# A change to a kernel

A Trainium2 kernel in raw Bass. Each change is traced through the code before it is run; then its result is given, and at the end why.

## The inputs

The reference program's inputs, by name, type and shape:

~~~text
x: float32 [2, 1024, 256]
ctx_1024: float32 [2, 154, 256]
fside_Bx16xSxS2_0: float32 [2, 16, 1024, 154]
mask_Bx16xSxS2_bk1: bool [2, 16, 1024, 154]
L0_attn_W_to: float32 [128, 256]
L0_attn_log_decay: float32 [64]
L0_attn_frequencies: float32 [64]
L0_attn_W_from: float32 [256, 128]
L0_attn_ln1_g: float32 [256]
L0_attn_ln1_b: float32 [256]
L0_attn_ln3_g: float32 [256]
L0_attn_ln3_b: float32 [256]
L0_attn_W_ffn1: float32 [1024, 256]
L0_attn_b_ffn1: float32 [1024]
L0_attn_W_ffn2: float32 [256, 1024]
L0_attn_b_ffn2: float32 [256]
L0_xattn_Wq: float32 [256, 256]
L0_xattn_bq: float32 [256]
L0_xattn_Wk: float32 [256, 256]
L0_xattn_bk: float32 [256]
L0_xattn_Wv: float32 [256, 256]
L0_xattn_bv: float32 [256]
L0_xattn_Wo: float32 [256, 256]
L0_xattn_bo: float32 [256]
L0_ffn_w1: float32 [1024, 256]
L0_ffn_conv_w: float32 [1024, 1, 3]
L0_ffn_conv_b: float32 [1024]
L0_ffn_w2: float32 [256, 1024]
L1_attn_Q: float32 [64, 256, 16]
L1_attn_K: float32 [64, 256, 16]
L1_attn_V: float32 [64, 256, 16]
L1_attn_W: float32 [256, 64, 16]
L1_xattn_q_weights: float32 [256, 16, 64]
L1_xattn_k_weights: float32 [256, 16, 64]
L1_xattn_v_weights: float32 [256, 16, 64]
L1_xattn_g_weights: float32 [256, 16, 64]
L1_xattn_g_bias: float32 [16, 64]
L1_xattn_o_weights: float32 [16, 64, 256]
L1_xattn_o_bias: float32 [256]
L1_ffn_w_gate: float32 [768, 256]
L1_ffn_w_up: float32 [768, 256]
L1_ffn_w_down: float32 [256, 768]
~~~

## The kernel

This version passes the check below. Parts that the changes do not touch are left out, as marked.

~~~python
from contextlib import ExitStack
import numpy as np
import concourse.bass as bass
from concourse import mybir
F32 = mybir.dt.float32
F32R = mybir.dt.float32r
BF16 = mybir.dt.bfloat16
U8 = mybir.dt.uint8
ALU = mybir.AluOpType
ACT = mybir.ActivationFunctionType
AX = mybir.AxisListType
P = 128
B, S, D = 2, 1024, 256
N = B * S
NT = N // P
BT = S // P
# ... lines 17 to 22 left out
EC = 8
# ... lines 24 to 40 left out
        self.eng, self.sem, self.met = eng, signal, {}
    def wait_ge(self, name, value):
        if value > self.met.get(name, 0):
            self.met[name] = value
            self.eng.wait_ge(self.sem(name), value)
class Order:
    def __init__(self):
        self.steps, self.number, self.count = [], {}, {}
    def add(self, *steps):
        for step in steps:
            kind = step[0]
            self.count[kind] = self.count.get(kind, 0) + 1
            self.number[step] = self.count[kind]
            self.steps.append(step)
    def at(self, *step):
        return self.number[step]
# ... lines 57 to 67 left out
def weave(first, second, lead=0, spare=0, heavy=1, cost=1.0):
    n, m = len(first), len(second)
    spent = lambda j: min(j, heavy) * cost + max(0, j - heavy)
    i = j = 0
    while i < n or j < m:
        if j >= m or (i < n and (i - lead) * spent(m) <= spent(j) * (n - spare - lead)):
            yield first[i]
            i += 1
        else:
            yield second[j]
            j += 1
class Kernel:
    pass
def rows(x, n=P):
    return bass.AP(x.tensor, x.offset, [[0, n], [1, x.shape[-1]]])
def lane_of(L, T):
    return {0: T % LANES, 1: T // BT, 2: T // BT, 3: 2 + T // BT, 4: T % WIDE, 5: T % LANES, 6: 0, 7: T % LANES}[L]
def turn_room(k, L, T):
    if ("turn", L, T) in k.room:
# ... lines 87 to 93 stand in the diff
    yield ("stats", L, T)
    yield ("aggr", L, T)
    yield ("unit", L, T)
    if L not in (3, 7):
        yield ("turn", L, T)
        yield ("put", L, T)
    if L == 7:
        yield ("store", T)
def norm_vector(e, w, k):
    sem, at = k.sem, k.order.at
    def src(L, T):
        return k.xt(T) if L == 0 else k.r4[:, lane_of(L, T), :]
    def stats(L, T):
        if L:
            w.wait_ge("ln.r", at("r", L, T))
        e.bn_stats(k.st6[:, lane_of(L, T), :], src(L, T)).then_inc(sem("ln.stats"), 1)
    def aggr(L, T):
        w.wait_ge("ln.stats", at("stats", L, T))
        e.bn_aggr(k.mv[:, lane_of(L, T), :], k.st6[:, lane_of(L, T), :]).then_inc(sem("ln.aggr"), 1)
    def unit(L, T):
        lane = lane_of(L, T)
        w.wait_ge("ln.rstd", at("aggr", L, T))
        if L in (0, 1):
# ... lines 117 to 119 left out
        dst = k.xs4[:, lane, :] if L in (0, 1, 7) else k.xt(T)
        e.tensor_scalar(dst, src(L, T), k.mv[:, lane, 0:1], k.rstd[:, lane, 1:2], ALU.subtract, ALU.mult).then_inc(sem("ln.unit"), 1)
    return {"stats": stats, "aggr": aggr, "unit": unit}
def norm_pool(e, w, k):
    sem, at = k.sem, k.order.at
    def aggr(L, T):
        rs = k.rstd[:, lane_of(L, T), :]
        w.wait_ge("ln.aggr", at("aggr", L, T))
        e.tensor_scalar(rs[:, 0:1], k.mv[:, lane_of(L, T), 1:2], 1e-5, None, ALU.add).then_inc(sem("ln.eps"), 1)
        w.wait_ge("ln.eps", at("aggr", L, T))
        e.tensor_tensor(rs[:, 1:2], rs[:, 0:1], k.neghalf[:, :], ALU.pow).then_inc(sem("ln.rstd"), 1)
    return {"aggr": aggr}
def norm_tensor(e, w, k):
    sem, at = k.sem, k.order.at
    def turn(L, T):
        lane = lane_of(L, T)
        w.wait_ge("ln.unit", at("unit", L, T))
# ... lines 137 to 144 left out
def norm_scalar(e, w, k):
    sem, at = k.sem, k.order.at
    def put(L, T):
        bank, half = turn_room(k, L, T)[0], net_half(L, T)
        w.wait_ge("ln.turn", at("turn", L, BT + T % BT if L in (1, 2) else T))
        if L in (0, 1):
            g = 4 * L
            for c in range(DC):
                m = e.activation(k.XT[:, c, T * P:(T + 1) * P], k.PS[:, bank, half + c * P:half + (c + 1) * P], ACT.Identity,
                                 scale=k.lnc[:, g + c:g + c + 1], bias=k.lnc[:, g + 2 + c:g + 3 + c])
        else:
            m = e.copy(k.XT[:, :, T * P:(T + 1) * P], k.PS[:, bank, half:half + D].rearrange("p (c q) -> p c q", c=DC))
        m.then_inc(sem("ln.put"), 1)
    return {"put": put}
def flips_tensor(e, w, k):
    sem = k.sem
    def flip(n):
        kind, srcs, dst, bank, by = k.flips[n]
# ... lines 163 to 178 left out
        if kind in ("qk", "v"):
            w.wait_ge("load." + kind, 32 if kind == "qk" else 16)
            w.wait_ge("t1.hb", EC * NT // 4)
            w.wait_ge("t1.tap", vector_chunk(NT // 4, 0))
            w.wait_ge("t1.xqT", NT // 2)
# ... lines 184 to 187 left out
        if ("flip", n) in k.room:
            w.wait_ge(*k.room["flip", n][1:])
        else:
            for name in ("scalar", "vector"):
                w.wait_ge("flip." + name, k.flip_free[n][name])
        ps, rows_, width = flip_space(k, n)
        idn = k.identb if kind in ("w1i", "w2i") else k.ident
        for q, x in enumerate(srcs):
            m = e.transpose(ps[0:width, q * rows_:(q + 1) * rows_], x, idn[0:rows_, 0:rows_])
        m.then_inc(sem("flip.turn"), 1)
    return {"flip": flip}
def flip_space(k, n):
    kind, srcs, dst, bank, by = k.flips[n]
    bank = k.room.get(("flip", n), (bank,))[0]
    return k.PS[:, bank, :] if srcs[0].dtype == F32 else k.PS[:, bank, :].bitcast(BF16), srcs[0].shape[0], srcs[0].shape[1]
def flip_source(k, n):
    kind, srcs, dst, bank, by = k.flips[n]
    ps, rows_, width = flip_space(k, n)
    src = ps[0:width, 0:len(srcs) * rows_]
    return dst, src.rearrange("p (h v) -> p h v", v=16) if kind in ("x0q", "x0k") else src
def flips_scalar(e, w, k):
    sem, at = k.sem, k.order.at
    def flip(n):
        if k.flips[n][4] != "scalar":
            return
        dst, src = flip_source(k, n)
        w.wait_ge("flip.turn", at("flip", n))
        if k.flips[n][0] == "x0q":
            e.mul(dst, src, 0.25).then_inc(sem("flip.scalar"), 1)
        else:
            e.copy(dst, src).then_inc(sem("flip.scalar"), 1)
    return {"flip": flip}
def flips_vector(e, w, k):
    sem, at = k.sem, k.order.at
    def flip(n):
        if k.flips[n][4] != "vector":
            return
        dst, src = flip_source(k, n)
        w.wait_ge("flip.turn", at("flip", n))
        e.tensor_copy(dst, src).then_inc(sem("flip.vector"), 1)
    return {"flip": flip}
def opening_tiles(k, sb, sc):
# ... lines 230 to 245 left out
    k.wj = sb("wj", [P, EC * D], scope=sc)
# ... lines 247 to 252 left out
    k.wr = [sb("t1", [P, EC * D], scope=sc), sb("t2", [P, DC * EC * P], scope=sc)]
    k.wi = [sb("t1i", [P, EC * D], BF16, scope=sc), sb("t2i", [P, DC * EC * P], BF16, scope=sc)]
def opening_order(k):
    o = k.order
    k.flip_of("spectral", [k.wt[:, 0:P], k.wt[:, P:D]], k.wtT[:, :, :].rearrange("p c f -> p (c f)"), 6, "vector")
    k.flip_of("spectral", [k.wf[:, c, :] for c in range(2)], k.wfT[:, :], 5, "vector")
    o.add(("open",))
    o.add(("flip", 0), ("flip", 1))
# ... lines 261 to 267 left out
def opening_sync(e, w, k):
    sem, a = k.sem, k.a
    def open_():
# ... lines 271 to 279 left out
        e.dma_start(k.wr[0][:, :].rearrange("p (c d) -> p c d", c=EC), a["L0_ffn_w1"].rearrange("(c p) d -> p c d", p=P)).then_inc(sem("load.ternary"), 16)
# ... lines 281 to 283 left out
def opening_scalar(e, w, k):
    sem, a = k.sem, k.a
    def open_():
        e.dma_start(k.b2r[:, :], rows(a["L0_attn_b_ffn2"])).then_inc(sem("load.spectral"), 16)
        for n, name in enumerate(("ln1_g", "ln1_b", "ln3_g", "ln3_b")):
            e.dma_start(k.lnc[:, 2 * n:2 * n + 2], a["L0_attn_" + name].rearrange("(c p) -> p c", p=P)).then_inc(sem("load.spectral"), 16)
        e.dma_start(k.b1c[:, :], a["L0_attn_b_ffn1"].rearrange("(c p) -> p c", p=P)).then_inc(sem("load.spectral"), 16)
        for b in range(B):
            for n, name in enumerate(("log_decay", "frequencies")):
# ... lines 293 to 296 left out
        for n, name in enumerate(("bq", "bk")):
# ... lines 298 to 311 left out
def opening_vector(e, w, k):
    sem = k.sem
# ... lines 314 to 348 left out
    def coefficients():
# ... lines 350 to 352 left out
        for dst, col in ((first[:, :, :, 0], 8), (first[:, :, :, 3], 8), (second[:, :, :, 0], 12), (second[:, :, :, 3], 7)):
            e.tensor_scalar(dst, dst, k.par[:, col:col + 1], None, ALU.add)
    return {"open": open_, "spectrum": spectrum, "coefficients": coefficients}
def opening_pool(e, w, k):
    sem = k.sem
# ... lines 358 to 376 left out
    sem = k.sem
# ... lines 378 to 385 left out
def recurrence_order(k):
    o = k.order
    for d in range(DC):
        for h in range(2):
            k.flip_of("ffn", [k.w1[:, c, d * P:(d + 1) * P] for c in range(4 * h, 4 * h + 4)], k.W1T[:, d, h * 512:(h + 1) * 512], 3 + h, "scalar")
    for n, j in enumerate(range(0, 8, 2)):
        k.flip_of("ffn", [k.w2[:, c, q * P:(q + 1) * P] for q in (j, j + 1) for c in range(2)],
                  k.W2T[:, j:j + 2, :].rearrange("p q d -> p (q d)"), 1 + n % 2, "scalar")
    first = list(range(2, len(k.flips)))
    for b in range(B):
        k.flip_of("context", [k.cm[:, b, c * P:(c + 1) * P] for c in range(DC)], k.ctxT[:, :, b * S2:b * S2 + P], 6 + b, "scalar")
# ... lines 397 to 436 left out
    for n, T in enumerate(k.near_tiles):
        needs["n.query", T] = [("put", 2, T)] + ([("r", 3, k.near_tiles[n - 2])] if n > 1 else [])
# ... lines 439 to 463 left out
        self.o, self.needs, self.steps = o, needs, iter(steps)
        self.take()
    def take(self):
        self.left, self.step = next(self.steps, (0, None))
    def offer(self, passed):
        while self.step and all(s in self.o.number for s in self.needs.get(self.step, ())):
# ... lines 470 to 477 left out
def network_chain(t):
    pair = [b * BT + t for b in range(B)]
    def norm(L, gap):
        for kind, wait in (("r", gap), ("stats", 0), ("aggr", 0), ("unit", 5), ("turn", 0), ("put", 0)):
# ... lines 482 to 491 left out
def recurrence_vector(e, w, k):
    sem, at = k.sem, k.order.at
    def tern_scale():
        w.wait_ge("aside", 1)
        e.tensor_scalar(k.wsc[:, 2:4], k.PS[:, 0, 0:2], 1.0 / (D * EC * P), 1e-5, ALU.mult, ALU.max).then_inc(sem("tern.factor"), 1)
# ... lines 497 to 517 left out
    def r(L, T):
# ... lines 519 to 521 left out
        else:
            w.wait_ge("net.down", at("down", 1, t))
            w.wait_ge("net.bias", at("down", b, t))
        e.scalar_tensor_tensor(k.r4[:, b, :], k.PS[:, 0, b * D:(b + 1) * D], 0.1, k.xt(T), ALU.mult, ALU.add).then_inc(sem("ln.r"), 1)
    return {"tern_scale": tern_scale, "tern_inverse": tern_inverse, "rec": rec, "carry": carry, "r12": r}
def recurrence_tensor(e, w, k):
    sem, at = k.sem, k.order.at
# ... lines 529 to 537 left out
    def from_(b, t):
        w.wait_ge("rec.out", t + 1)
        if t:
            w.wait_ge("ln.put", at("put", 2, BT + t - 1))
        e.matmul(k.PS[:, 0, b * D:(b + 1) * D], k.zs[:, b, :], k.wfT[:, :], start=True, stop=True).then_inc(sem("net.from"), 1)
    def up(t, j):
        for b in range(B):
            w.wait_ge("ln.put", at("put", 1, b * BT + t))
# ... lines 546 to 556 left out
def recurrence_scalar(e, w, k):
    sem, at = k.sem, k.order.at
# ... lines 559 to 570 left out
    def tern_round():
        w.wait_ge("tern.factor", 2)
        for n in range(2):
            e.activation(k.wr[n][:, :], k.wr[n][:, :], ACT.Identity, scale=k.wsc[:, 4 + n:5 + n], bias=k.magic[:, 0:1]).then_inc(sem("tern.scalar"), 1)
    def tern_int():
        for n in range(2):
            w.wait_ge("tern.clip", n + 1)
            e.activation(k.wi[n][:, :], k.wr[n][:, :], ACT.Identity, bias=k.magic[:, 1:2]).then_inc(sem("tern.scalar"), 1)
    def up(t, j):
# ... lines 580 to 582 left out
        e.activation(k.hT[:, j, :, :].rearrange("p b q -> p (b q)"), k.PS[:, j % 2, 0:B * P], ACT.Gelu, bias=k.b1c[:, j:j + 1]).then_inc(sem("net.gelu"), 1)
# ... lines 584 to 593 left out
def recurrence_pool(e, w, k):
    sem, at = k.sem, k.order.at
# ... lines 596 to 605 left out
    def r(L, T):
        if L == 1:
            w.wait_ge("ln.r", at("r", L, T))
            e.tensor_tensor(k.xt(T), k.xt(T), k.r4[:, T // BT, :], ALU.add).then_inc(sem("net.added"), 1)
    def down(b, t):
        w.wait_ge("net.added", at("down", b, t))
        e.tensor_tensor(k.xt(b * BT + t), k.xt(b * BT + t), k.b2s[:, :], ALU.add).then_inc(sem("net.bias"), 1)
# ... lines 613 to 640 left out
def near_sums(T):
    yield 24, ("n.mix", T)
    yield 8, ("n.spread", T)
# ... lines 644 to 647 left out
    yield 1, ("stats", 3, T)
    yield 1, ("aggr", 3, T)
    yield 5, ("unit", 3, T)
def near_tensor(e, w, k):
    sem, at, PS = k.sem, k.order.at, k.PS
    def key(m):
        w.wait_ge("flip.scalar", k.x0flipped)
# ... lines 655 to 664 left out
    def query(T):
        n = at("n.query", T)
        w.wait_ge("ln.put", at("put", 2, T))
# ... lines 668 to 674 left out
    def score(T, part):
        n, b = at("n.query", T), T // BT
# ... lines 677 to 692 left out
    def turned(T):
        n, b = at("n.query", T), T // BT
# ... lines 695 to 705 left out
    def mix(T):
        n, b = at("n.query", T), T // BT
# ... lines 708 to 717 left out
    def spread(T):
# ... lines 719 to 722 left out
        y.then_inc(sem("n.spread"), 1)
# ... lines 724 to 735 left out
    return {"n.key": key, "n.value": value, "n.query": query, "n.score": score, "n.peak": peak, "n.turned": turned, "n.mix": mix, "n.spread": spread, "n.back": back, "n.out": out}
def near_scalar(e, w, k):
    sem, at, PS = k.sem, k.order.at, k.PS
    def key(m):
        w.wait_ge("n.key", m + 1)
        w.wait_ge("x0.ones", 1)
        e.activation(k.nkT[:, m, :, 0:S2], PS[:, m, 0:B * S2].rearrange("p (b s) -> p b s", b=B), ACT.Identity, bias=k.x0col[:, 4 + m:5 + m]).then_inc(sem("n.k"), 1)
    def queries(n):
        for m in range(4):
            y = e.activation(k.nqT[:, n % 2, m, :], PS[:, 2 + n % 2, m * P:(m + 1) * P], ACT.Identity, bias=k.x0qs[:, m:m + 1])
# ... lines 746 to 764 left out
    def mix(T):
        n = at("n.query", T)
        w.wait_ge("n.mix", n)
        w.wait_ge("n.spread", n - 1)
# ... lines 769 to 775 left out
def near_vector(e, w, k):
    sem, at, PS = k.sem, k.order.at, k.PS
# ... lines 778 to 786 left out
    def top(T, part):
# ... lines 788 to 790 left out
        for j in range(4):
            if part:
                dst, src = k.nnm[:, 3, j, 0:1], PS[:, 4 + j, 0:S2]
            else:
                dst, src = k.nnm[:, 0:3, j, 0], PS[:, 4 + j, 0:3 * S2].rearrange("p (m s) -> p m s", m=3)
            e.tensor_reduce(dst, src, AX.X, ALU.max, negate=True).then_inc(sem("n.max"), 1)
    def normal(T):
        n = at("n.query", T)
        own = PS[:, 2 + n % 2, :].rearrange("p (h v) -> p h v", v=32)
        w.wait_ge("n.spread", n)
# ... lines 801 to 810 left out
def near_pool(e, w, k):
    sem, at = k.sem, k.order.at
    def out(T):
        w.wait_ge("ln.put", at("put", 2, T))
        e.tensor_tensor(k.xt(T), k.xt(T), k.x0bo[:, :], ALU.add).then_inc(sem("n.offset"), 1)
    return {"n.out": out}
def ternary_tiles(k, sb, sc):
    k.hb = sb("hb", [P, B, EC, S + 2], scope=sc)
    k.cw = sb("cw", [P, EC, 4], scope=sc)
    k.s1 = sb("s1", [P, 2, 4, 4], scope=sc)
    k.s2 = sb("s2", [P, 2, 4, 4], scope=sc)
    k.tqT = sb("tqT", [P, 2, DC, 512], scope=sc)
    k.cv = sb("cv", [P, RING, 512], scope=sc)
    k.cd = sb("cd", [P, 2, 3, P], scope=sc)
    k.hs = sb("hs", [P, 2, 512, EC], scope=sc)
    k.mxt = sb("mxt", [P, 512], scope=sc)
    k.dg = sb("dg", [P, 4, P], scope=sc)
    k.rsb = sb("rsb", [P, 512], scope=sc)
    k.hm_ = sb("hm_", [P, WIDE, P, EC], scope=sc)
    k.hq = sb("hq", [P, WIDE, P, EC], BF16, scope=sc)
RING = 9
def by_tensor(j):
    return j % 4 == 3
def vector_chunk(u, j):
    return EC * 3 // 4 * u + j - j // 4
def vector_silu(n):
    u, r = divmod(n, EC * 3 // 4)
    return EC * u + r + r // 3 + 1
# ... lines 839 to 893 stand in the diff
        e.tensor_reduce(s[:, 0, :], src, AX.X, ALU.max, apply_absolute_value=True).then_inc(sem(name), 1)
        w.wait_ge(name, 5 * u + 1)
        e.tensor_scalar(s[:, 0, :], s[:, 0, :], 1e-5, None, ALU.max).then_inc(sem(name), 1)
        w.wait_ge(name, 5 * u + 2)
        e.reciprocal(s[:, 1, :], s[:, 0, :]).then_inc(sem(name), 1)
        e.tensor_scalar(s[:, 3, :], s[:, 0, :], weight, 1.0 / 127.0, ALU.mult, ALU.mult).then_inc(sem(name), 1)
        w.wait_ge(name, 5 * u + 3)
        e.tensor_scalar(s[:, 2, :], s[:, 1, :], 127.0, None, ALU.mult).then_inc(sem(name), 1)
    def steps1(u):
        small("t1.small", u, k.s1[:, u % 2, :, :], k.X[:, 4 * u * D:4 * (u + 1) * D].rearrange("p (t d) -> p t d", t=4), k.wsc[:, 2:3])
    def round1(T):
        w.wait_ge("t1.scale", T + 1)
        e.tensor_scalar(k.xs4[:, T % 4, :], k.xs4[:, T % 4, :], MAGIC, k.s1[:, T // 4 % 2, 3, T % 4:T % 4 + 1], ALU.subtract, ALU.mult).then_inc(sem("t1.round"), 1)
    def diagonals():
        w.wait_ge("load.ternary", 64)
        for q in range(2):
            for n in range(3):
                y = e.tensor_scalar(k.cd[:, q, n, :], k.ident[:, :], k.cw[:, 4 * q + 3, n:n + 1], None, ALU.mult)
        y.then_inc(sem("t2.diagonals"), 1)
    def conv(u, j):
        if by_tensor(j):
            return
        n = vector_chunk(u, j)
        y = k.cv[:, n % RING, :]
        w.wait_ge("zero", 3)
        w.wait_ge("t1.tap", n + 1)
        e.scalar_tensor_tensor(y, tap(k, u, j, 0), k.cw[:, j, 0:1], y, ALU.mult, ALU.add).then_inc(sem("t2.taps"), 1)
        w.wait_ge("t2.taps", 2 * n + 1)
        if u % 2 == 0:
            w.wait_ge("t1.hb", EC * (u + 1) + j + 1)
        e.scalar_tensor_tensor(y, tap(k, u, j, 2), k.cw[:, j, 2:3], y, ALU.mult, ALU.add).then_inc(sem("t2.taps"), 1)
    def most(u):
        w.wait_ge("t2.silu", EC * (u + 1))
        w.wait_ge("t2.across", u)
        e.tensor_reduce(k.mxt[:, :], k.hs[:, u % 2, :, :], AX.X, ALU.max, apply_absolute_value=True).then_inc(sem("t2.max"), 1)
    def steps2(u):
        w.wait_ge("t2.across", u + 1)
        small("t2.small", u, k.s2[:, u % 2, :, :], PS[:, 3, :].rearrange("p (t q) -> p t q", t=4), k.wsc[:, 3:4])
    def diag(u):
        w.wait_ge("t2.small", 5 * (u + 1))
        w.wait_ge("t2.spread", u)
        inverse = bass.AP(k.s2, (u % 2 * 4 + 2) * 4, [[32, P], [1, 4], [0, P]])
        e.tensor_tensor(k.dg[:, :, :], bass.AP(k.ident, 0, [[P, P], [0, 4], [1, P]]), inverse, ALU.mult).then_inc(sem("t2.diag"), 1)
    def scale2(T):
        u, q = T // 4, T % 4
        w.wait_ge("t2.rsb", u + 1)
        w.wait_ge("t2.round", T - 1)
        e.tensor_tensor(k.hm_[:, T % 2, :, :], k.hs[:, u % 2, q * P:(q + 1) * P, :], bass.AP(k.rsb, q * P, [[512, P], [1, P], [0, EC]]), ALU.mult).then_inc(sem("t2.scale"), 1)
    def round2(T):
        w.wait_ge("t2.scale", T + 1)
        w.wait_ge("t2.mm", T - 1)
        e.tensor_scalar(k.hq[:, T % 2, :, :], k.hm_[:, T % 2, :, :], MAGIC, MAGIC, ALU.add, ALU.subtract).then_inc(sem("t2.round"), 1)
    def r(L, T):
        w.wait_ge("t2.mm", T + 1)
        e.scalar_tensor_tensor(k.r4[:, T % 2, :], PS[:, 4 + T % 2, 0:D], k.s2[:, T // 4 % 2, 3, T % 4:T % 4 + 1], k.xt(T), ALU.mult, ALU.add).then_inc(sem("ln.r"), 1)
    return {"t1.steps": steps1, "t1.round": round1, "t2.diagonals": diagonals, "t2.conv": conv, "t2.max": most, "t2.steps": steps2, "t2.diag": diag, "t2.scale": scale2, "t2.round": round2, "r4": r}
def tap(k, u, j, n):
    return k.hb[:, u // 2, j, u % 2 * 512 + n:u % 2 * 512 + n + 512]
def ternary_tensor(e, w, k):
    sem, at, PS = k.sem, k.order.at, k.PS
    def turn1(u, hf):
        w.wait_ge("t1.round", 4 * u + 2 * hf + 2)
        w.wait_ge("t1.xqT", at("t1.turn", u, hf) - 1)
        for c in range(DC):
            for q in range(2):
                m = e.transpose(PS[:, 2, (2 * c + q) * P:(2 * c + q + 1) * P], k.xs4[:, 2 * hf + q, c * P:(c + 1) * P], k.ident[:, :])
        m.then_inc(sem("t1.turn"), 1)
    def mm1(u, j):
        n = EC * u + j + 1
        w.wait_ge("t1.xqT", 2 * u + 2)
        if n > 2:
            w.wait_ge("t1.hb", n - 2)
            before = divmod(n - 3, EC)
            if not by_tensor(before[1]):
                w.wait_ge("t1.tap", vector_chunk(*before) + 1)
        for c in range(DC):
            m = e.matmul(PS[:, n % 2, :], k.w1f[:, c, j * P:(j + 1) * P], k.tqT[:, u % 2, c, :], start=c == 0, stop=c == DC - 1)
        m.then_inc(sem("t1.mm"), 1)
    def conv(u, j):
        if not by_tensor(j):
            return
# ... lines 975 to 983 stand in the diff
        w.wait_ge("t2.rsb", u)
        for q in range(4):
            m = e.transpose(PS[:, 3, q * P:(q + 1) * P], k.mxt[:, q * P:(q + 1) * P], k.ident[:, :])
        m.then_inc(sem("t2.across"), 1)
    def spread(u):
        w.wait_ge("t2.diag", u + 1)
        e.matmul(PS[:, 3, :], k.ones[:, :], k.dg[:, :, :].rearrange("p t q -> p (t q)"), start=True, stop=True).then_inc(sem("t2.spread"), 1)
# ... lines 991 to 997 stand in the diff
    return {"t1.turn": turn1, "t1.mm": mm1, "t2.conv": conv, "t2.across": across, "t2.spread": spread, "t2.mm": mm2}
def ternary_scalar(e, w, k):
    sem, at, a, PS = k.sem, k.order.at, k.a, k.PS
    def taps():
        e.dma_start(k.cw[:, :, 0:3], a["L0_ffn_conv_w"].rearrange("(c p) o t -> p c (o t)", p=P)).then_inc(sem("load.ternary"), 16)
        e.dma_start(k.cw[:, :, 3], a["L0_ffn_conv_b"].rearrange("(c p) -> p c", p=P)).then_inc(sem("load.ternary"), 16)
    def scale1(T):
        u = T // 4
        w.wait_ge("t1.small", 5 * (u + 1))
        if u:
            w.wait_ge("t1.turn", at("t1.turn", u - 1, T % 4 // 2))
        e.activation(k.xs4[:, T % 4, :], k.xt(T), ACT.Identity, scale=k.s1[:, u % 2, 2, T % 4:T % 4 + 1], bias=k.magic[:, 0:1]).then_inc(sem("t1.scale"), 1)
    def turn1(u, hf):
        w.wait_ge("t1.turn", at("t1.turn", u, hf))
        if u >= 2:
            w.wait_ge("t1.mm", EC * (u - 1))
        e.copy(k.tqT[:, u % 2, :, hf * 256:(hf + 1) * 256], PS[:, 2, :].rearrange("p (c q) -> p c q", c=DC)).then_inc(sem("t1.xqT"), 1)
    def mm1(u, j):
        n = EC * u + j + 1
        w.wait_ge("load.ternary", 64)
        w.wait_ge("t1.mm", n)
        e.copy(tap(k, u, j, 1), PS[:, n % 2, :]).then_inc(sem("t1.hb"), 1)
        if by_tensor(j):
            return
        v = vector_chunk(u, j)
# ... lines 1023 to 1035 stand in the diff
            e.activation(dst, k.cv[:, v % RING, :], ACT.Silu).then_inc(sem("t2.silu"), 1)
    def spread(u):
# ... lines 1038 to 1044 stand in the diff
        e.memset(k.hb[:, :, :, 0:S + 2:S + 1], 0.0).then_inc(sem("zero"), 1)
    return {"taps": taps}
def causal_tiles(k, sb, sc, inner):
    k.YT = sb("YT", [P, HP, S], scope=sc)
    k.WzT = sb("WzT", [P, HP, D], scope=sc)
    k.fsrc = sb("fsrc", [P, 3 * IC * D], scope=sc)
    k.fraw = {n: k.fsrc[:, i * IC * D:(i + 1) * IC * D] for i, n in enumerate(("gate", "up", "down"))}
    k.fam = sb("fam", [P, 3, IC * D // 32], scope=sc)
    k.fs = sb("fs", [P, 3, IC * D // 32], scope=sc)
    k.wqkv = [sb(f"w{n}T", [P, DC, H * 64], scope=inner) for n in "qkv"]
    for n, (kind, srcs, dst, bank, by) in enumerate(k.flips):
        if kind in ("qk", "v"):
            k.flips[n] = (kind, srcs, k.wqkv[dst[0]][:, dst[1], dst[2] * 512:(dst[2] + 1) * 512], bank, by)
    k.wz = k.YT[:, 6:8, :]
    k.wzp = [t[:, :, :].rearrange("p n d -> p (n d)") for t in (k.r4, k.xs4)]
    k.qT = [sb(f"qT{s}", [P, S], scope=inner) for s in range(2)]
    k.kT = [sb(f"kT{s}", [P, S], scope=inner) for s in range(2)]
    k.V = [sb(f"V{s}", [P, BT, P], scope=inner) for s in range(2)]
    k.px = [sb(f"px{s}", [P, 2, S], scope=inner) for s in range(2)]
    k.pT = [sb(f"pT{s}", [P, 2 * BT, P], scope=inner) for s in range(2)]
# ... lines 1065 to 1068 left out
def causal_order(k):
    o = k.order
    n0 = len(k.flips)
    for n, p in enumerate(range(0, HP, 2)):
        k.flip_of("wz", [k.wzp[c][:, q * P:(q + 1) * P] for q in (p, p + 1) for c in range(DC)],
                  k.WzT[:, p:p + 2, :].rearrange("p q d -> p (q d)"), 4 + n % 2, ("vector", "scalar")[n % 2])
    wz = [[("wzp",)]] + [[("flip", n)] for n in range(n0, len(k.flips))]
    o.add(("causal_load", 2), ("causal_setup",))
    def prepare(u):
        return [[("cq", u, 0)], [("ck", u, 0)], [("cv", u, 0)], [("cq", u, 1)], [("ck", u, 1)], [("cv", u, 1)]]
    def tail(b):
        groups = []
        for T in range(b * BT, (b + 1) * BT):
            chain = list(norm_chain(5, T))
            groups.append([("zout", T), *chain[:3]])
            groups.append(chain[3:])
        return groups
    units = [(u, qt) for u in range(2 * HP) for qt in range(BT)]
    for group in prepare(0):
        o.add(*group)
    for n, (u, qt) in enumerate(units):
        if qt == 0:
            rest = prepare(u + 1) if u + 1 < len(units) // BT else []
# ... lines 1092 to 1099 left out
        for _ in range(min(total, 1 - (1 - total) * qt // (BT - 1)) - (total - len(rest))):
            o.add(*rest.pop(0))
# ... lines 1102 to 1106 left out
    k.turned = {by: sum(k.flips[x[1]][4] == by for x in o.steps if x[0] == "flip") for by in ("scalar", "vector")}
    k.piece, causal, free, made = {}, [], [("c.q", 0)] * 3, [0, 0]
    for step in o.steps:
        ends = []
        if step[0] in ("cq", "ck", "cv"):
            ends = [(step, "c." + step[0][1], o.at(*step))]
        elif step[0] == "zout" and step[1] < BT:
            ends = [(step, "ln.r", o.at("r", 5, step[1]))]
        elif step[0] == "flip" and k.flips[step[1]][0] == "wz":
            by = k.flips[step[1]][4]
            ends = [(step, "flip." + by, sum(k.flips[x[1]][4] == by for x in o.steps if x[0] == "flip" and x[1] <= step[1]))]
        elif step[0] == "turn" and step[1] == 5 and step[2] < BT:
            ends = [(step, "ln.put", o.at("put", *step[1:]))]
        elif step[0] == "ct":
            for i in range(len(causal_groups(step[2]))):
# ... lines 1122 to 1124 left out
                ends.append((step + (i,), ("c.pT.vector", "c.pT.scalar")[by], made[by]))
        for key, name, value in ends:
            n = len(causal) % 3
            causal.append(key)
            k.room[key] = ((4, 5, 7)[n], *free[n])
            free[n] = (name, value)
def tail_order(k):
# ... lines 1132 to 1134 left out
    for n, nm in enumerate(k.fraw):
        extra += [[("f.weight", n, i)] for i in range(4)]
        n0 = len(k.flips)
        if nm == "down":
            u = k.fraw[nm].rearrange("p (c d) -> p c d", c=DC)
            for i, m in enumerate(range(0, IC, 2)):
                k.flip_of(nm, [u[:, c, q * P:(q + 1) * P] for q in (m, m + 1) for c in range(DC)],
                          k.wdT[:, m:m + 2, :].rearrange("p m d -> p (m d)"), 2 + i % 2, "scalar")
        else:
            u = k.fraw[nm].rearrange("p (c d) -> p c d", c=IC)
            for i, (d, m) in enumerate((d, m) for d in range(DC) for m in range(2)):
                k.flip_of(nm, [u[:, c, d * P:(d + 1) * P] for c in range(3 * m, 3 * m + 3)], k.wT[nm][:, d, m * 384:(m + 1) * 384], 2 + i % 2, "scalar")
        extra += [[("flip", i)] for i in range(n0, len(k.flips))]
    extra, late = extra[:12], extra[12:]
    for m in range(HP):
        extra.append([("x.key", m)] + ([("x.value", m // 4, (0, 512)[m // 2 % 2])] if m % 2 else []))
# ... lines 1151 to 1153 left out
    chains = [[[("zout", T)], [("r", 5, T), ("stats", 5, T), ("aggr", 5, T)], [("unit", 5, T), ("turn", 5, T), ("put", 5, T)]] for T in range(BT, NT)]
    rounds = len(chains) + 2
    for n in range(rounds):
        o.add(*[step for i, chain in enumerate(chains) if 0 <= n - i < 3 for step in chain[n - i]])
        for _ in range(len(extra) * (n + 1) // rounds - len(extra) * n // rounds):
            o.add(*extra[_ + len(extra) * n // rounds])
    for T in range(BT, NT):
        k.room["turn", 5, T] = (T % 2, "ln.r", o.at("r", 5, T))
# ... lines 1162 to 1164 left out
def causal_groups(qt):
    blocks = [(h, j) for h in (1, 0) for j in range(qt + 1)]
    return [blocks[i:i + 4] for i in range(0, len(blocks), 4)]
def causal_tensor(e, w, k):
    sem, at, PS = k.sem, k.order.at, k.PS
    def cq(u, blk):
        b, pair = u // HP, u % HP
        bank, name, value = k.room["cq", u, blk]
# ... lines 1173 to 1176 left out
    def ck(u, blk):
        b, pair = u // HP, u % HP
        bank, name, value = k.room["ck", u, blk]
# ... lines 1180 to 1183 left out
    def cv(u, hf):
        b, pair = u // HP, u % HP
        bank, name, value = k.room["cv", u, hf]
        w.wait_ge(name, value)
        for q in range(4):
            t0 = b * S + (hf * 4 + q) * P
# ... lines 1190 to 1211 left out
    def ct(u, qt):
        ring = (at("cs", u, qt) - 1) % 2
        w.wait_ge("c.normal1", at("cn", u, qt))
        for i, group in enumerate(causal_groups(qt)):
            bank, name, value = k.room["ct", u, qt, i]
            w.wait_ge(name, value)
            for q, (h, j) in enumerate(group):
# ... lines 1219 to 1235 left out
    def zout(T):
        t, bank = T % BT, T % 2
        w.wait_ge("c.y", 2 * (T // BT + 1) * HP)
        for by in ("scalar", "vector"):
            w.wait_ge("flip." + by, k.turned[by])
        if T < BT:
            bank, name, value = k.room["zout", T]
            w.wait_ge(name, value)
        elif t >= 2:
            w.wait_ge("ln.put", at("put", 5, T - 2))
# ... lines 1246 to 1249 left out
def causal_scalar(e, w, k):
    sem, at, PS = k.sem, k.order.at, k.PS
    def cq(u, blk):
        w.wait_ge("c.qmm", at("cq", u, blk))
        e.mul(k.qT[u % 2][:, blk * 512:(blk + 1) * 512], PS[:, k.room["cq", u, blk][0], :], 1.0 / 256).then_inc(sem("c.q"), 1)
    def cs(u, qt):
        n = at("cs", u, qt) - 1
        width = (qt + 1) * P
        for h in range(2):
# ... lines 1259 to 1261 left out
            if n >= 2:
                pu, pqt = divmod(n - 2, BT)
                w.wait_ge("c.turn", k.piece["ct", pu, pqt, len(causal_groups(pqt)) - 1][2])
            e.activation(k.px[n % 2][:, h, 0:width], src, ACT.Exp, bias=k.cnm[:, n % 4, h:h + 1], accum_out=k.cl[:, n % 4, h:h + 1]).then_inc(sem("c.exp"), 1)
    def ct(u, qt):
        ring = (at("cs", u, qt) - 1) % 2
        for i, group in enumerate(causal_groups(qt)):
            by, _, n = k.piece["ct", u, qt, i]
            if by == "scalar":
                w.wait_ge("c.turn", n)
                e.copy(k.pT[ring][:, 4 * i:4 * i + len(group), :].rearrange("p b q -> p (b q)"), PS[:, k.room["ct", u, qt, i][0], 0:len(group) * P]).then_inc(sem("c.pT.scalar"), 1)
# ... lines 1273 to 1277 left out
def causal_vector(e, w, k):
    sem, at, PS = k.sem, k.order.at, k.PS
# ... lines 1280 to 1283 left out
    def ck(u, blk):
        w.wait_ge("c.kmm", at("ck", u, blk))
        e.tensor_copy(k.kT[u % 2][:, blk * 512:(blk + 1) * 512], PS[:, k.room["ck", u, blk][0], :]).then_inc(sem("c.k"), 1)
    def cv(u, hf):
        w.wait_ge("c.vmm", at("cv", u, hf))
        e.tensor_copy(k.V[u % 2][:, hf * 4:hf * 4 + 4, :].rearrange("p j v -> p (j v)"), PS[:, k.room["cv", u, hf][0], :]).then_inc(sem("c.v"), 1)
# ... lines 1290 to 1298 left out
    def ct(u, qt):
        ring = (at("cs", u, qt) - 1) % 2
        for i, group in enumerate(causal_groups(qt)):
            by, _, n = k.piece["ct", u, qt, i]
            if by == "vector":
                w.wait_ge("c.turn", n)
                e.tensor_copy(k.pT[ring][:, 4 * i:4 * i + len(group), :].rearrange("p b q -> p (b q)"), PS[:, k.room["ct", u, qt, i][0], 0:len(group) * P]).then_inc(sem("c.pT.vector"), 1)
# ... lines 1306 to 1314 left out
    def r(L, T):
        ln = T % LANES
        w.wait_ge("c.zout", at("zout", T))
        e.scalar_tensor_tensor(k.r4[:, ln, :], PS[:, k.room["zout", T][0] if T < BT else T % 2, 0:D], 1.0 / 16, k.xt(T), ALU.mult, ALU.add).then_inc(sem("ln.r"), 1)
    return {"wzp": wzp, "ck": ck, "cv": cv, "cs": cs, "ct": ct, "cn": cn, "r5": r}
def causal_pool(e, w, k):
    sem, at = k.sem, k.order.at
# ... lines 1322 to 1331 left out
def causal_sync(e, w, k):
    sem, a = k.sem, k.a
    def load(part):
        if part < 2:
            w.wait_ge("t2.silu", EC * 2 * (part + 1))
            for n in ((0, 1), (2,))[part]:
                e.dma_start(k.raw[n], a["L1_attn_" + "QKV"[n]].rearrange("q d h -> q (d h)")).then_inc(sem(("load.qk", "load.v")[part]), 16)
# ... lines 1339 to 1343 left out
    return {"causal_load": load}
# ... lines 1345 to 1393 left out
            o.add(("turn", 6, g - 2), ("put", 6, g - 2), ("f.tile", g - 2))
# ... lines 1395 to 1400 left out
    T = NT - 1
    o.add(("stats", 6, T), ("aggr", 6, T), ("unit", 6, T), ("turn", 6, T), ("put", 6, T), ("f.tile", T))
# ... lines 1403 to 1405 left out
    for step in k.order.steps:
# ... lines 1407 to 1417 left out
def cross_tensor(e, w, k):
    sem, at, PS = k.sem, k.order.at, k.PS
# ... lines 1420 to 1439 left out
    def query(g, hf):
# ... lines 1441 to 1445 left out
        project("q", g, hf, bank).then_inc(sem("x.query"), 1)
# ... lines 1447 to 1464 left out
    def gate(g, hf):
        bank, name, value = k.xroom["x.gate", g, hf]
        w.wait_ge(name, value)
        project("g", g, hf, bank).then_inc(sem("x.gate"), 1)
# ... lines 1469 to 1481 left out
    def out(g):
        w.wait_ge("x.y", at("x.mix", g, 1))
        if g:
            w.wait_ge("ln.r", at("r", 6, g - 1))
            w.wait_ge("ln.put", at("put", 6, g - 1))
# ... lines 1487 to 1490 left out
def cross_scalar(e, w, k):
    sem, at, PS = k.sem, k.order.at, k.PS
# ... lines 1493 to 1498 left out
    def query(g, hf):
        w.wait_ge("x.query", at("x.query", g, hf))
        e.mul(k.xqT[:, 4 * hf:4 * hf + 4, :].rearrange("p m q -> p (m q)"), PS[:, k.xroom["x.query", g, hf][0], :], 0.125).then_inc(sem("x.qT"), 1)
# ... lines 1502 to 1513 left out
    def gate(g, hf):
        bank = k.xroom["x.gate", g, hf][0]
        w.wait_ge("x.gate", at("x.gate", g, hf))
        if g:
            w.wait_ge("x.y", at("x.mix", g - 1, hf))
# ... lines 1519 to 1523 left out
def cross_vector(e, w, k):
    sem, at, PS = k.sem, k.order.at, k.PS
# ... lines 1526 to 1560 left out
    def mix(g, hf):
        w.wait_ge("x.mix", at("x.mix", g, hf))
        w.wait_ge("x.gT", at("x.gate", g, hf))
        blocks = slice(4 * hf, 4 * hf + 4)
        e.scalar_tensor_tensor(k.xyT[:, blocks, :].rearrange("p m q -> p (m q)"), k.xgT[:, blocks, :].rearrange("p m q -> p (m q)"), 1.0,
                               PS[:, k.xroom["x.mix", g, hf][0], :], ALU.add, ALU.mult).then_inc(sem("x.y"), 1)
# ... lines 1567 to 1572 left out
    sem, at = k.sem, k.order.at
# ... lines 1574 to 1592 left out
    sem, a, at = k.sem, k.a, k.order.at
# ... lines 1594 to 1616 left out
def swiglu_order(k):
# ... lines 1618 to 1638 left out
    ahead = 3
# ... lines 1640 to 1652 left out
def swiglu_sync(e, w, k):
    sem, a, at = k.sem, k.a, k.order.at
    def store(T):
        w.wait_ge("ln.unit", at("unit", 7, T))
# ... lines 1657 to 1662 left out
def swiglu_vector(e, w, k):
    sem, at, PS = k.sem, k.order.at, k.PS
# ... lines 1665 to 1687 left out
    def tile(T):
        w.wait_ge("ln.unit", at("unit", 6, T))
# ... lines 1690 to 1745 left out
    def round_(T):
        w.wait_ge("f.scaled", N // 512 + T + 1)
        w.wait_ge("f.down", T - LANES + 1)
        e.tensor_scalar(k.oq[:, T % LANES, :, :], k.G[:, :, T * P:(T + 1) * P], MAGIC, None, ALU.subtract).then_inc(sem("f.round"), 1)
# ... lines 1750 to 1754 left out
def swiglu_tensor(e, w, k):
    sem, at, PS = k.sem, k.order.at, k.PS
# ... lines 1757 to 1763 left out
    def mm(h, v, m):
# ... lines 1765 to 1769 left out
        x.then_inc(sem("f.mm"), 1)
    def down(T):
        ln = T % LANES
        w.wait_ge("f.round", T + 1)
# ... lines 1774 to 1779 left out
def swiglu_scalar(e, w, k):
    sem, at, PS = k.sem, k.order.at, k.PS
    s = lambda n: k.stp[:, n:n + 1]
    up, down = k.magic[:, 0:1], k.magic[:, 1:2]
    def input_(i):
        x = k.XT[:, :, i * 512:(i + 1) * 512]
        w.wait_ge("f.step", SCALES[0])
        e.activation(x, x, ACT.Identity, scale=s(5), bias=up).then_inc(sem("f.scaled"), 1)
    def mm(h, v, m):
        n, i, m = at("f.mm", h, v, m), v // 2, v % 2 * HALF + m
        w.wait_ge("f.mm", n)
        e.copy((k.G, k.U)[h][:, m, i * 512:(i + 1) * 512], PS[:, (n - 1) % 4, :]).then_inc(sem("f.copy"), 1)
    def even(v):
        g = part(k.G, v)
        w.wait_ge("f.step", SCALES[1])
        e.activation(g, g, ACT.Identity, scale=s(6), bias=up).then_inc(sem("f.gq"), 1)
        w.wait_ge("f.gq", 2 * v + 1)
        e.activation(g, g, ACT.Identity, bias=down).then_inc(sem("f.gq"), 1)
        w.wait_ge("f.gq", 2 * v + 2)
        w.wait_ge("f.value", 2 * (v - 2))
        e.activation(k.sg[:, v % 3, :, :], g, ACT.Sigmoid, scale=s(1)).then_inc(sem("f.sigmoid"), 1)
    def up_(v):
        u = part(k.U, v)
        w.wait_ge("f.step", SCALES[2])
        e.activation(u, u, ACT.Identity, scale=s(7), bias=up).then_inc(sem("f.tu"), 1)
    def times(v):
        g = part(k.G, v)
        w.wait_ge("f.step", SCALES[3])
        e.activation(g, g, ACT.Identity, scale=s(8), bias=up).then_inc(sem("f.t3"), 1)
    def round_(T):
        g = k.G[:, :, T * P:(T + 1) * P]
        w.wait_ge("f.step", SCALES[4])
        e.activation(g, g, ACT.Identity, scale=s(9), bias=up).then_inc(sem("f.scaled"), 1)
    return {"f.in": input_, "f.mm": mm, "f.even": even, "f.up": up_, "f.times": times, "f.round": round_}
def walk(e, w, k, steps):
    for step in k.order.steps:
# ... lines 1816 to 1848 left out
        k.a, k.out, k.sem, k.order = a, out, Signals(nc, ctx), Order()
        k.flips = []
        def sb(name, shape, dt=F32, scope=None):
            return (scope or ctx).enter_context(nc.sbuf_tensor(name, shape, dt))
        k.PS = ctx.enter_context(nc.psum_tensor("PS", [P, 8, 512], F32))
# ... lines 1854 to 1867 left out
        k.flip_of = lambda *entry: k.flips.append(entry)
# ... lines 1869 to 1872 left out
        k.room = {}
# ... lines 1874 to 1902 left out
        for step in k.order.steps:
# ... lines 1904 to 1908 left out
        for step in k.order.steps:
# ... lines 1910 to 1940 left out
~~~

## The check

Each version is built for the chip and then run in the instruction-level simulator with its race detector on. The run must end, and the outputs must be finite and agree with the reference within bounds. A version can fail by a data race, a semaphore race, a deadlock, NaN or inf, wrong values, a read of memory that it has not written, or a refusal by the build. The simulator fills memory that was never written with NaN and refuses most reads of bytes that still belong to an earlier tile.

## Change 1, to the kernel above

~~~diff
--- before.py
+++ after.py
@@ -87,7 +87,7 @@
         return k.room["turn", L, T]
     return 7 - lane_of(L, T), "ln.put", k.turn_before.get((L, T), 0)
 def net_half(L, T):
-    return D if L == 4 else T // BT * D if L in (1, 2, 5) else 0
+    return T // BT * D if L in (1, 2, 5) else 0
 def norm_chain(L, T):
     if L:
         yield ("r", L, T)
@@ -839,55 +839,56 @@
 def ternary_order(k):
     o = k.order
     blocks = NT // 4
-    def quantise(u):
-        return [[("t1.steps", u)]] + [[("t1.scale", T), ("t1.round", T)] for T in range(4 * u, 4 * u + 4)] + [[("t1.turn", u, 0), ("t1.turn", u, 1)]]
-    def finish(u):
-        tiles = range(4 * u, 4 * u + 4)
-        groups = [[], [("t2.max", u)], [("t2.across", u)], [("t2.steps", u), ("t2.diag", u), ("t2.spread", u)]]
-        parts = [[[("t2.scale", T)], [("t2.round", T), ("t2.mm", T)], [("r", 4, T), ("stats", 4, T), ("aggr", 4, T)], [("unit", 4, T), ("turn", 4, T), ("put", 4, T)]] for T in tiles]
-        for n in range(len(tiles) + 3):
-            groups.append([step for i in range(len(tiles)) if 0 <= n - i < 4 for step in parts[i][n - i]])
-        return groups
-    o.add(("taps",), ("t2.diagonals",))
-    for group in quantise(0):
-        o.add(*group)
-    ahead, behind = [], []
-    for p in range(blocks + 2):
-        if p + 1 < blocks:
-            ahead = quantise(p + 1)
-        if 0 <= p - 2 < blocks:
-            behind = [a + b for a, b in zip(behind + [[]] * len(finish(p - 2)), finish(p - 2))]
-        if p == 3:
-            o.add(("causal_load", 0))
-        for j in range(EC):
-            if p < blocks:
-                o.add(("t1.mm", p, j))
-            n = EC * (p - 1) + j - 1
-            if 0 <= n < EC * blocks:
-                o.add(("t2.conv", n // EC, n % EC))
-            if j > 1 and ahead:
-                o.add(*ahead.pop(0))
-            if behind:
-                o.add(*behind.pop(0))
-    n0, n = len(k.flips), 0
+    slots = {}
+    def put(n, *steps):
+        slots.setdefault(n, []).extend(steps)
     k.raw = [x[0:64, :] for x in (k.hb[:, 0, :, :].rearrange("p j s -> p (j s)")[:, 0:D * H], k.hb[:, 0, :, :].rearrange("p j s -> p (j s)")[:, D * H:2 * D * H],
                                   k.hb[:, 1, :, :].rearrange("p j s -> p (j s)")[:, 0:D * H])]
+    n0 = len(k.flips)
     for m in range(3):
         v = k.raw[m].rearrange("q (d h) -> q h d", h=H)
         for c in range(DC):
             for hf in range(2):
-                k.flip_of(("qk", "qk", "v")[m], [v[:, hf * 8 + q, c * P:(c + 1) * P] for q in range(8)], (m, c, hf), n % 3, ("vector", "scalar")[n % 2])
-                n += 1
-    flips = [("flip", i) for i in range(n0, len(k.flips))]
-    o.add(("causal_load", 1))
-    for group in behind:
-        o.add(*group)
-        o.add(*flips[:2])
-        flips = flips[2:]
-    o.add(*flips)
+                k.flip_of(("qk", "qk", "v")[m], [v[:, hf * 8 + q, c * P:(c + 1) * P] for q in range(8)], (m, c, hf), len(k.flips) % 3, "scalar")
+    o.add(("taps",), ("t1.steps", 0))
+    o.add(*[("t1.scale", T) for T in range(4)], *[("t1.round", T) for T in range(4)], ("t1.turn", 0, 0), ("t1.turn", 0, 1), ("t2.diagonals",))
+    for u in range(blocks):
+        for j in range(EC):
+            put(EC * (u + 1) + j + 2, ("t2.silu", u, j))
+    for u in range(blocks):
+        for j in range(EC):
+            put(EC * u + j, ("t1.mm", u, j))
+            put(EC * (u + 1) + j + 1, ("t2.conv", u, j))
+    for u in range(blocks):
+        n = EC * (u + 2) + 2
+        put(n, ("t2.max", u))
+        put(n + 1, ("t2.across", u))
+        put(n + 2, ("t2.steps", u), ("t2.diag", u))
+        put(n + 3, ("t2.spread", u))
+        for i, T in enumerate(range(4 * u, 4 * u + 4)):
+            put(n + 4 + i, ("t2.scale", T), ("t2.round", T))
+            put(n + 5 + i, ("t2.mm", T))
+            put(n + 6 + i, ("r", 4, T), ("stats", 4, T), ("aggr", 4, T))
+            put(n + 7 + i, ("unit", 4, T))
+            put(n + 8 + i, ("turn", 4, T), ("put", 4, T))
+    for u in range(1, blocks):
+        n = EC * (u - 1)
+        put(n, ("t1.steps", u))
+        for i, T in enumerate(range(4 * u, 4 * u + 4)):
+            put(n + 1 + i, ("t1.scale", T))
+            put(n + 2 + i, ("t1.round", T))
+        put(n + 4, ("t1.turn", u, 0))
+        put(n + 6, ("t1.turn", u, 1))
+    n = EC * (blocks + 1) + 2
+    put(EC * 3 + 2, ("causal_load", 0))
+    put(n, ("causal_load", 1))
+    for i in range(12):
+        put(n + (i // 2 if i < 8 else i - 3), ("flip", n0 + i))
+    for n in sorted(slots):
+        o.add(*slots[n])
     o.meet()
     for T in range(NT):
-        k.room["turn", 4, T] = (4 + T % 2, "ln.r", o.at("r", 4, T))
+        k.room["turn", 4, T] = (6, "ln.put", o.at("put", 4, T) - 1)
 def ternary_vector(e, w, k):
     sem, at, PS = k.sem, k.order.at, k.PS
     def small(name, u, s, src, weight):
@@ -975,9 +976,9 @@
         w.wait_ge("zero", 3)
         w.wait_ge("t2.diagonals", 1)
         w.wait_ge("t1.hb", EC * (u + (u + 1) % 2) + j + 1)
-        w.wait_ge("t2.silu", EC * (u - 1) + j + 1)
+        w.wait_ge("t2.silu", EC * u + j - 3)
         for n in range(3):
-            m = e.matmul(PS[:, 6 + j // 4, :], k.cd[:, j // 4, n, :], tap(k, u, j, n), start=n == 0, stop=n == 2)
+            m = e.matmul(PS[:, 7, :], k.cd[:, j // 4, n, :], tap(k, u, j, n), start=n == 0, stop=n == 2)
         m.then_inc(sem("t2.conv"), 1)
     def across(u):
         w.wait_ge("t2.max", u + 1)
@@ -991,7 +992,7 @@
     def mm2(T):
         w.wait_ge("t2.round", T + 1)
         if T >= 2:
-            w.wait_ge("ln.put", at("put", 4, T - 2))
+            w.wait_ge("ln.r", at("r", 4, T - 2))
         for j in range(EC):
             m = e.matmul(PS[:, 4 + T % 2, 0:D], k.hq[:, T % 2, :, j], k.w2i[:, j, :], start=j == 0, stop=j == EC - 1)
         m.then_inc(sem("t2.mm"), 1)
@@ -1023,13 +1024,13 @@
         if v >= RING:
             w.wait_ge("t2.silu", vector_silu(v - RING))
         e.activation(k.cv[:, v % RING, :], PS[:, n % 2, :], ACT.Identity, scale=k.cw[:, j, 1:2], bias=k.cw[:, j, 3:4]).then_inc(sem("t1.tap"), 1)
-    def conv(u, j):
+    def silu(u, j):
         dst = k.hs[:, u % 2, :, j]
         if u >= 2:
             w.wait_ge("t2.scale", 4 * (u - 1))
         if by_tensor(j):
             w.wait_ge("t2.conv", 2 * u + j // 4 + 1)
-            e.activation(dst, PS[:, 6 + j // 4, :], ACT.Silu, bias=k.cw[:, j, 3:4]).then_inc(sem("t2.silu"), 1)
+            e.activation(dst, PS[:, 7, :], ACT.Silu, bias=k.cw[:, j, 3:4]).then_inc(sem("t2.silu"), 1)
         else:
             v = vector_chunk(u, j)
             w.wait_ge("t2.taps", 2 * v + 2)
@@ -1038,7 +1039,7 @@
         w.wait_ge("t2.spread", u + 1)
         w.wait_ge("t2.scale", 4 * u)
         e.copy(k.rsb[:, :], PS[:, 3, :]).then_inc(sem("t2.rsb"), 1)
-    return {"taps": taps, "t1.scale": scale1, "t1.turn": turn1, "t1.mm": mm1, "t2.conv": conv, "t2.spread": spread}
+    return {"taps": taps, "t1.scale": scale1, "t1.turn": turn1, "t1.mm": mm1, "t2.silu": silu, "t2.spread": spread}
 def ternary_pool(e, w, k):
     sem = k.sem
     def taps():
~~~

### Trace

1. The diff, in order.
   - `net_half`: L=4 now gives offset 0.
   - `ternary_order`: rebuilt as numbered slots. The 12 raw flips all go to "scalar", with banks `len(k.flips) % 3`.
   - `k.room["turn", 4, T]`: bank 6, waiting on the previous put.
   - Tensor `conv`: bank 7 for both j=3 and j=7, with a new `t2.silu` threshold.
   - `mm2`: waits on `ln.r` instead of `ln.put`.
   - Scalar `conv` becomes step `t2.silu`, reading bank 7.

2. Turns for L=4. Tensor writes bank 6, columns 0..255. `put` computes its half by `net_half` = 0 and takes its bank from `turn_room`, so both sides agree. Turn T waits for `at("put",4,T)-1`, the put just before it in order, so put T-1 has drained bank 6. For T=0 that is the last earlier put. Conv no longer touches bank 6, and flips use banks 0 to 2. No other ternary user of bank 6 is printed.

3. Can `mm2` overwrite bank 4+T%2 too early? The bank's only reader is now `r(4,T-2)`, counted by `ln.r`. Slots for block u have n=8(u+2)+2, with mm2 at n+5+i and r at n+6+i. For T=2, mm2 is in slot 25 and r(0) in slot 24. For T=4, mm2 is in slot 31 and r(2) in slot 26. The wait is sufficient and cannot cycle.

4. Bank 7 is shared by j=3 and j=7. The threshold is `EC * u + j - 3`. For j=3 it is 8u, which is silu(u-1,7). For j=7 it is 8u+4, which is silu(u,3). At u=0 these are 0 and 4; at u=2, 16 and 20; at u=3, 24 and 28. Each is exactly the preceding reader of bank 7. The order of silu steps is u-major, so the counts hold. The scalar side waits `t2.conv` at 2u+j//4+1, unchanged. The bank × quadrant collision named in the Trainium skill's PSUM page therefore cannot arise between these two engines.

5. Does moving silu make a cycle? silu(u,j) sits in slot 8u+j+10, conv in 8u+j+9 and mm1 in 8u+j.
   - conv(u,7), in slot 8u+16, needs silu(u,3) in slot 8u+13.
   - conv(u,3), in slot 8u+12, needs silu(u-1,7) in slot 8u+9.
   - An even-u conv needs hb of (u+1,j), in slot 8u+8+j, one earlier.
   - Ring reuse: at (1,4) v=9 and silu number 1 is in slot 10, while mm1 is in slot 12. At (2,0) v=12 and number 5 is in slot 14, against 16. At (2,4) v=15 and number 9 is in slot 18, against 20. The same offsets repeat for u=3.
   All point backwards in the order.

6. hs reuse. silu(2,0), slot 26, waits for 4 scales. Scales 0..3 are in slots 22..25. Scale 0 needs rsb 1 from the scalar spread in slot 21, which needs diag (20), across (19) and max (18). max(0) needs silu 8, slot 17. silu(3,0), slot 34, needs scale 8, whose step is in slot 33. No cycle.

7. Block quantities.
   - Spread(1), slot 29, needs scale 4, slot 25. max(1), slot 26, needs across 1, slot 19.
   - Round T waits `t2.mm` T-1: round 4 is in slot 30 and mm2(2) in slot 25.
   - r(T) reuses r4 lane T%2 after unit(T-2), at least one slot earlier on Vector. Pool writes rstd of T only after Vector's aggr(T), issued after that unit.
   - s2[u%2] is rewritten in slot 36 for u=2, after r(3) in slot 27.

8. First stage. For u=1, steps are in slot 0, scales in 1..4, rounds in 2..5 and turns in 4 and 6. Turn 0 needs two rounds, done by slot 3. Turn 1 needs round 7, slot 5. mm1(1,0), slot 8, needs xqT 4. For u=3, steps are in slot 16 and turns in 20 and 22, needing mm1 16 from slot 15. In block 0 four scales now precede four rounds. They use four different xs4 lanes, so nothing is overwritten.

9. The loads. `causal_load` 0 in slot 26 waits silu 16, the last of which is in slot 25. It overwrites `hb[:, 0]`, whose taps are finished by then. The two raws span 8192 of 8208 columns. Load 1 in slot 42 waits silu 32, from slot 41.

10. Flips. Flips 0..7 occupy slots 42..45 and flips 8..11 slots 47..50. Banks 0, 1 and 2 are freed by `t1.hb` 32, `t1.tap` 24 and `t1.xqT` 8. Reuse among flips follows `flip_free`, whose computation is left out. The scalar reader matches the recorded "scalar" tag.

11. Flip destinations. `causal_tiles` redirects them to `k.wqkv` in scope `inner`. Could those bytes overlap live ternary tiles? Formerly the first flips came after all scales; now flip 2 is in slot 43, before `t2.steps` 3 in slot 44 and r(15) in slot 51. If both groups began at the same base, wq would start at 32768+8192+18432+576+576=60544 with IC=6. Its second half would then cover s2 at 65920, still read by r. The scope nesting is in left-out lines, so the base is not established. hb, tqT and cv are dead by slot 42, because silu(3,7) precedes the flips on Scalar. This stays a real but unproven risk.

12. Names. `t2.silu` as a step exists only in the scalar table; `t2.conv` remains in the Vector and Tensor tables. The `t2.silu` semaphore is still incremented once per chunk. `meet` still closes the phase before causal rooms 4, 5 and 7 start with zero waits.

13. Every printed wait closes. The riskiest new printed access is bank 7, written by conv(u,7) after conv(u,3); `w.wait_ge("t2.silu", EC * u + j - 3)` closes it. The remaining doubt is the placement of wqkv against s2, hm_ and hs under the earlier flips. The forecast is that the version passes.

Verdict before the run: it passes the check (chance of passing: 66 in 100).

### Result

The version passed the check. It also gave the right result on a Trainium2 chip.

## Why change 1 passed

A near version deadlocked:

~~~text
DeadlockException: Deadlock detected!
simulate(): machine quiescent with 50 timeline(s) still parked — deadlock:
  core 0 I-10694: parked on SemWait { wait: SyncWait { sync_type: semaphore, id: 147, ant_name: Some("t1_mm"), wait_mode: sem_ge_imm, wait_value: Some(27), wait_reg: None }, receive_overhead_ns: 8 }
  core 0 I-17943: parked on SemWait { wait: SyncWait { sync_type: semaphore, id: 158, ant_name: Some("t2_mm"), wait_mode: sem_ge_imm, wait_value: Some(3), wait_reg: None }, receive_overhead_ns: 7 }
[cut]
~~~

From that version to this one:

~~~diff
--- before.py
+++ after.py
@@ -88,5 +88,5 @@
     return 7 - lane_of(L, T), "ln.put", k.turn_before.get((L, T), 0)
 def net_half(L, T):
-    return D if L == 4 else T // BT * D if L in (1, 2, 5) else 0
+    return T // BT * D if L in (1, 2, 5) else 0
 def norm_chain(L, T):
     if L:
@@ -889,5 +889,5 @@
     o.meet()
     for T in range(NT):
-        k.room["turn", 4, T] = (4 + T % 2, "ln.r", o.at("r", 4, T))
+        k.room["turn", 4, T] = (6, "ln.put", o.at("put", 4, T) - 1)
 def ternary_vector(e, w, k):
     sem, at, PS = k.sem, k.order.at, k.PS
@@ -977,7 +977,7 @@
         w.wait_ge("t2.diagonals", 1)
         w.wait_ge("t1.hb", EC * (u + (u + 1) % 2) + j + 1)
-        w.wait_ge("t2.silu", EC * (u - 1) + j + 1)
+        w.wait_ge("t2.silu", EC * u + j - 3)
         for n in range(3):
-            m = e.matmul(PS[:, 6 + j // 4, :], k.cd[:, j // 4, n, :], tap(k, u, j, n), start=n == 0, stop=n == 2)
+            m = e.matmul(PS[:, 7, :], k.cd[:, j // 4, n, :], tap(k, u, j, n), start=n == 0, stop=n == 2)
         m.then_inc(sem("t2.conv"), 1)
     def across(u):
@@ -993,5 +993,5 @@
         w.wait_ge("t2.round", T + 1)
         if T >= 2:
-            w.wait_ge("ln.put", at("put", 4, T - 2))
+            w.wait_ge("ln.r", at("r", 4, T - 2))
         for j in range(EC):
             m = e.matmul(PS[:, 4 + T % 2, 0:D], k.hq[:, T % 2, :, j], k.w2i[:, j, :], start=j == 0, stop=j == EC - 1)
@@ -1031,5 +1031,5 @@
         if by_tensor(j):
             w.wait_ge("t2.conv", 2 * u + j // 4 + 1)
-            e.activation(dst, PS[:, 6 + j // 4, :], ACT.Silu, bias=k.cw[:, j, 3:4]).then_inc(sem("t2.silu"), 1)
+            e.activation(dst, PS[:, 7, :], ACT.Silu, bias=k.cw[:, j, 3:4]).then_inc(sem("t2.silu"), 1)
         else:
             v = vector_chunk(u, j)
~~~

The place most likely to break is Tensor's `mm2` against the later-scheduled turn and put. Block 0 has n=18: mm2(2) is in slot 25, r(0) in slot 24, turn(0) and put(0) in slot 26. `w.wait_ge("ln.r", at("r", 4, T - 2))` therefore names work that needs nothing behind mm2(2) on Tensor.

The near version waits for `at("put", 4, T - 2)`. put(0) needs turn(0), which stands behind mm2(2) on Tensor's own queue, so Tensor blocks on itself.

The message fits. `t1_mm` 27 is Scalar's wait for mm1(3,2), slot 26, the first mm1 behind mm2(2). `t2_mm` 3 is most likely r(4,2), also slot 26, which needs mm2(2). The Tensor wait itself is cut off, but the code pins it.

The kernel before the change had the put wait too. There turn and put of T-2 were added ahead of mm2(T), in the same group or, for the first two tiles of a block, in an earlier one, which protected it.

Waiting only for `ln.r` is sound because the turn left banks 4 and 5 for bank 6, with `net_half` 0. Both convs then share bank 7, guarded by `EC * u + j - 3`. The deciding rule is in the code: a queue issues in program order, so its wait must not need a later step of that queue.

The trace in hindsight. Step 3 decided it, with mm2(2) in slot 25 and r(0) in slot 24; steps 2 and 4 close the bank moves that make its wait sufficient. Step 11 is false in "hb, tqT and cv are dead by slot 42": `k.raw` is a view of hb, `causal_load` 1 fills part of it in slot 42, and flips read it through slot 50. Steps 10 and 11 rested on left-out lines, for `flip_free` and the scope bases. The pass in the check and on the chip shows that the feared overlap of wqkv with s2 did no harm there; the layout itself stays unprinted.

To carry over. When steps are rescheduled into slots, check for each wait on a queue that the awaited step, and all it needs from that same queue, stands earlier. When such a wait is loosened to an earlier reader, check that every later reader has left the bank.
